# A change to a kernel

A Trainium2 kernel in raw Bass. Each change is traced through the code before it is run; then its result is given, and at the end why.

## The inputs

From the reference program:

~~~python
kernel_name = 'mk_decoder_preln_d1_seqx_r4_2eb16f'
~~~

The reference program's inputs, by name, type and shape:

~~~text
x: float32 [4, 512, 1024]
ctx_1024: float32 [4, 64, 256]
mask_SxS2_ff0: float32 [512, 64]
L0_attn_Wq: float32 [1024, 1024]
L0_attn_bq: float32 [1024]
L0_attn_Wk: float32 [512, 1024]
L0_attn_bk: float32 [512]
L0_attn_Wv: float32 [512, 1024]
L0_attn_bv: float32 [512]
L0_ffn_gate_q: int32 [3584, 1024]
L0_ffn_gate_absmax: float32 [57344]
L0_ffn_up_q: int32 [3584, 1024]
L0_ffn_up_absmax: float32 [57344]
L0_ffn_down_q: int32 [1024, 3584]
L0_ffn_down_absmax: float32 [57344]
~~~

## The kernel

This version passes the check below. Parts that the changes do not touch are left out, as marked.

~~~python
import math
import numpy as np
import concourse.bass as bass
from concourse import mybir
from collections import namedtuple
from contextlib import ExitStack
FP32 = mybir.dt.float32
FP16 = mybir.dt.float16
BF16 = mybir.dt.bfloat16
INT32 = mybir.dt.int32
ALU = mybir.AluOpType
ACT = mybir.ActivationFunctionType
AX_X = mybir.AxisListType.X
B, T, C = 4, 512, 1024
H, KV, D = 32, 16, 32
TC, KVX = 64, 8
M = 3584
P = 128
CT = C // P
QT = T // P
RT = B * QT
UNITS = KV // 4
PAIRS = 4
CHUNKS = 5
MC = M // P
GROUPS = MC // 2
HALF = 512
# ... lines 28 to 44 left out
    view = words if dt == FP32 else words.bitcast(dt)
    names = "abcde"[:len(shape) - 1]
    return view.rearrange(f"p ({' '.join(names)}) -> p {' '.join(names)}", **dict(zip(names, shape[1:])))
class Memory:
# ... lines 49 to 55 stand in the diff
            self.taken += words
            return shaped(arena[:, self.taken - words:self.taken], shape, dt)
        self.x2T = carve([P, 2, CT, P], FP16)
        self.s32 = carve([P, 2, HALF], FP32)
        self.o32 = carve([P, 2, QT, 2, D], FP32)
        self.k_raw = carve([P, KVX, TC], FP32)
        self.k_cut = carve([P, 2, KVX, TC], FP16)
        self.p_h = carve([P, 2, CHUNKS, HALF], FP16)
        self.kx_h = carve([P, KVX, 4 * TC], FP16)
        self.kx_l = carve([P, KVX, 4 * TC], FP16)
        self.ox32 = carve([P, 2, 8, D], FP32)
        self.v_raw = carve([P, KVX, D], FP32)
# ... lines 68 to 82 stand in the diff
        self.ident_b = sb("ident_b", [P, P], BF16)
        self.mask_qk = sb("mask_qk", [P, P], BF16)
        self.mask_kq = sb("mask_kq", [P, P], BF16)
        small = sb("small", [P, 3 * UNITS + 3], FP32)
        self.bias_qk = small[:, 0:3 * UNITS].rearrange("p (u k) -> p u k", k=3)
        self.minus_half, self.above, self.below = [small[:, 3 * UNITS + n:3 * UNITS + n + 1] for n in range(3)]
        self.vx_l = sb("vx_l", [P, KVX, 2 * (D + 1)], FP16)
        self.x_unit = sb("x_unit", [P, 2, QT, 2, P], FP32)
        self.x_row = sb("x_row", [P, 2, C], FP32)
        self.xT = sb("xT", [P, QT, 2, CT, P], FP16)
        self.x1T = sb("x1T", [P, 2, CT, P], FP16)
        self.xn = sb("xn", [P, 2, C], FP32)
# ... lines 95 to 100 stand in the diff
        self.bank = [self.ps[:, i, :] for i in range(8)]
        units = [self.x_unit[:, n, :, :, :].rearrange("p q a r -> p (q a r)") for n in range(2)]
        self.last_row = [self.x_row[:, 0, :]] + units + [self.x_row[:, 1, :]]
        self.feed_homes(arena)
    def feed_homes(self, arena):
        def flat(buf, dims):
            return buf[:].rearrange(f"p {dims} -> p ({dims})")
        def pieces(buf, size):
            return [buf[:, at:at + size] for at in range(0, buf.shape[1], size)]
# ... lines 110 to 114 left out
        p_h, p_l = [[buf[:, b, 1:CHUNKS, :].rearrange("p k n -> p (k n)").bitcast(FP32) for b in range(2)]
                    for buf in (self.p_h, self.p_l)]
        unit = [self.x_unit[:, n, :, :, :].rearrange("p q a r -> p (q a r)") for n in range(2)]
        block = 2 * KT * HALF
# ... lines 119 to 122 left out
        self.fx1 = arena[:, 0:4 * strip].bitcast(FP16).rearrange("p (j m a c n) -> p j m a c n", j=4, m=7, a=2, c=KT)
        self.copies = x1T.bitcast(FP32).rearrange("p (n t) -> p n t", n=2)
        self.sums = [[self.proj32[:, n, :] for n in range(2)] + pieces(nat, HALF),
                     pieces(k_rows.bitcast(FP32), HALF) + [q_rows[:, 14 * HALF:16 * HALF].bitcast(FP32)]]
        units = pieces(q_rows, 2 * HALF) + pieces(k_rows, 2 * HALF) + pieces(x1T, 2 * HALF)
        self.fw = [[at.rearrange("p (a n) -> p a n", a=2) for at in units[7 * n:7 * n + 7]] for n in range(2)]
        self.codes = flat(self.proj32, "a t").bitcast(INT32).rearrange("p (a t) -> p a t", a=2)
        self.scales = nat[:, 0:2 * HALF].rearrange("p (a t) -> p a t", a=2)
        held = pieces(w_l[:, 3 * block:4 * block].bitcast(FP32), HALF) + [nat[:, 2 * HALF:3 * HALF]]
        self.line_first, self.line = held + [p_l[1][:, 0:HALF]], held + [self.p32[:, 2, :]]
        self.quarter_first = pieces(p_h[0], HALF) + pieces(p_h[1], HALF)
        self.quarter = pieces(xT[:, block:2 * block].bitcast(FP32), HALF)
        self.w_sum_first, self.w_sum = pieces(p_l[0], HALF), [self.p32[:, n, :] for n in range(2)]
        self.c32 = self.x_row[:, 0, :].rearrange("p (n t) -> p n t", n=2)
        self.h32 = pieces(xT[:, 0:block].bitcast(FP32), HALF) + pieces(unit[0], HALF) + pieces(unit[1], HALF)
        self.h_box = flat(self.xn, "n c")[:, 0:3 * HALF].bitcast(FP16).rearrange("p (s q a n) -> p s q a n", s=3, q=4, a=2)
        self.quarter_early = flat(self.xn, "n c")[:, 3 * HALF:4 * HALF]
        self.down = [self.x_row[:, 1, :].bitcast(FP16)] + pieces(q_rows[:, 0:4 * C], 2 * C) + pieces(w_h, 2 * C) \
# ... lines 141 to 144 left out
        self.y = [arena[:, C * r:C * r + C] for r in range(14)] + [xT[:, 0:block].bitcast(FP32)[:, C * r:C * r + C]
                                                                    for r in range(2)]
class Feed:
# ... lines 148 to 160 left out
    SUM_OF = {M2: (0, 1, ALU.add), M1: (2, 1, ALU.add), M6: (0, 2, ALU.subtract), M5: (2, 3, ALU.add),
              M7: (3, 1, ALU.subtract)}
# ... lines 163 to 168 left out
    def __init__(self, nc, ctx, t, dram):
        def sb(name, shape, dt):
            return ctx.enter_context(nc.sbuf_tensor(name, shape, dt))
        def sem(name):
# ... lines 173 to 179 stand in the diff
        self.pair_stat = sem("pair_stat")
        self.pair_root = sem("pair_root")
        self.pair_xn = sem("pair_xn")
        self.pair_turned = sem("pair_turned")
# ... lines 184 to 219 left out
        for which in range(1 if j >= self.SET else 2):
            src = self.dram["x2"][2 * (j // 4) + which, P * (j % 4):P * (j % 4) + P, :]
            sp.dma_start(self.row(j, which), src).then_inc(self.pair_loaded[j % 2], 16)
    def stat(self, dve, j, last_ready=None):
        dve.wait_ge(self.pair_loaded[j % 2], 32 * (j // 2 + 1) if j < self.SET else 64 + 16 * ((j - self.SET) // 2 + 1))
        for which in range(2):
# ... lines 226 to 228 left out
            for half in range(2):
                self.nc.vector.bn_stats(self.stats[:, which, half, :], row[:, HALF * half:HALF * half + HALF])\
# ... lines 231 to 241 left out
    def normal(self, dve, j):
# ... lines 243 to 245 left out
        for which in range(2):
            row = self.row(j, which)
            self.nc.vector.tensor_scalar(row, row, self.mean_var[:, j % 2, which, 0:1],
                                         self.rstd[:, j % 2, which:which + 1], ALU.subtract, ALU.mult)\
                .then_inc(self.pair_xn, 1)
    def turn(self, pe, j, phase):
# ... lines 252 to 258 left out
        for dst, (which, half) in zip(self.turned_banks(j), (((0, 0), (1, 1)), ((1, 0), (0, 1)))[phase]):
            for c in range(self.KT):
                at = P * (self.KT * half + c)
                mm = self.nc.tensor.transpose(self.t.bank[dst][:, P * c:P * c + P], self.row(j, which)[:, at:at + P],
                                              self.t.ident[:, :])
            mm.then_inc(self.pair_turned, 1)
# ... lines 265 to 302 left out
        at = [self.down_tile(d) for d in range(len(self.EARLY))]
        return at.index(t) if t in at else None
# ... lines 305 to 371 left out
    def subtract(self, dve, t):
# ... lines 373 to 413 left out
    def cut_low(self, pool, k, m):
        pool.wait_ge(self.w_high, 7 * k + self.CUT_AT[m] + 1)
        self.nc.gpsimd.tensor_tensor(self.t.fw[k % 2][m][:, 1, :], self.w_source(k, m), self.t.fw[k % 2][m][:, 0, :],
                                     ALU.subtract).then_inc(self.w_low, 1)
Rest = namedtuple("Rest", "banks_free arena_free scores_done scores_turned row_done")
def attention(nc, ctx, block, t, feed, dram):
    def sb(name, shape, dt):
        return ctx.enter_context(nc.sbuf_tensor(name, shape, dt))
# ... lines 422 to 438 left out
    p32 = t.p32
    p_h = t.p_h
    p_l = t.p_l
# ... lines 442 to 457 left out
    bank = t.bank
    S_BANK, PROJ_BANK, T_BANK, O_BANK, XO_BANK = 0, 2, 4, 6, 7
    MAX_COL = 264
    S_OF, T_OF = (0, 0, 1, 0, 1), (0, 1, 0, 1, 1)
    XS_OF, XT_OF = 1, 0
    zeroed = sem("zeroed")
    selected = sem("selected")
# ... lines 465 to 497 left out
    v_low = sem("v_low")
# ... lines 499 to 502 left out
    max_out = sem("max_out")
    max_stacked = [sem(f"max_stacked{i}") for i in range(2)]
    t_scored = sem("t_scored")
    t_exp = sem("t_exp")
    p_high = sem("p_high")
    p_low = sem("p_low")
    o_done = sem("o_done")
    o_recip = sem("o_recip")
    o_read = sem("o_read")
# ... lines 512 to 525 left out
    NP = UNITS * PAIRS
    NS = B * NP
    NU = B * UNITS
    NX = QT * 4
# ... lines 530 to 538 stand in the diff
        return kind_in(s - 1) if k == 0 else None
    def v_cut_in(s):
        for u in ((s + 2) // 4, (s + 3) // 4):
            if 0 <= u < NU and s == PAIRS * u - 2:
# ... lines 543 to 566 left out
    def turn_bank(s):
        return T_BANK + 1 if s == TO - 1 else PROJ_BANK + 1 - s % 2
# ... lines 569 to 580 left out
    LS_BANK, LT_BANK, LO_BANK, LN_BANK = 0, 5, 4, 1
# ... lines 582 to 610 left out
    def t_place(hh, kt, qt):
        if kt == 0:
            return hh, P * qt
        if kt == 1:
            return 2 + hh, P + P * (qt - 1)
        if kt == 2:
            return 4, 256 * hh + P * (qt - 2)
        return 2 + hh, 0
    @block.sync
    def _(sp):
# ... lines 621 to 646 left out
        def store_x1(u):
            sp.wait_ge(o_added, PAIRS * (u + 1))
# ... lines 649 to 676 left out
        def stack_rows(u, kind):
            if kind == 0 and u >= 2:
                sp.wait_ge(t_scored, CHUNKS * PAIRS * (u - 1))
# ... lines 680 to 689 left out
        def stack_max(m):
            u, half = m // 2, m % 2
            sp.wait_ge(max_out, m + 1)
# ... lines 693 to 792 left out
        for s in range(0, TO):
            step(s)
            if s == NS + 1:
# ... lines 796 to 809 left out
        for j in range(2):
            rows, cols = slice(TC * j, TC * j + TC), slice((D + 1) * j, (D + 1) * j + D)
            sp.dma_start(t.vx_last[rows, :, cols], dram["ctx_v"][B - 1, :, :].rearrange("t (g d) -> t g d", d=D))\
# ... lines 813 to 836 left out
    def _(pool):
# ... lines 838 to 841 left out
        def low_part(f):
            n, k = f // CHUNKS, f % CHUNKS
            pool.wait_ge(p_high, f + 1)
            nc.gpsimd.tensor_tensor(p_l[:, n % 2, k, :], p32[:, f % 3, :], p_h[:, n % 2, k, :],
                                    ALU.subtract).then_inc(p_low, 1)
        def add_pair(n):
            u, j = n // PAIRS, n % PAIRS
            if j == 0:
                pool.wait_ge(x_loaded[u % 2], 16 * QT * (u // 2 + 1))
            pool.wait_ge(o_read, n + 1)
            x = x_unit[:, u % 2, :, :, D * j:D * j + D]
            nc.gpsimd.tensor_tensor(x, o32[:, n % 2, :, :, :], x, ALU.add).then_inc(o_added, 1)
        def shift(x, s):
            pool.wait_ge(x_topped, x + 1)
            s = s.rearrange("p (a t) -> p a t", t=TC)
            nc.gpsimd.tensor_tensor(s, s, s_top[:, x % 4, :].unsqueeze(2).broadcast_to([P, 8, TC]), ALU.subtract)\
# ... lines 858 to 860 left out
            pool.wait_ge(x_read, x + 1)
            cols = row[:, 8 * D * (n % 4):8 * D * (n % 4 + 1)]
            nc.gpsimd.tensor_tensor(cols, ox32[:, x % 2, :, :].rearrange("p a d -> p (a d)"), cols, ALU.add)\
                .then_inc(x_added, 1)
# ... lines 865 to 885 stand in the diff
                add_cross(y, x_row[:, x1_slot(y % NX // 4), :])
            pair_lows(s, 1)
        def pair_lows(s, at):
            for j, lows in ((pair_in(s - 2), ((5, 6), ())), (pair_in(s - 1), ((2, 3), (4,))), (pair_in(s), ((), (0, 1)))):
# ... lines 890 to 892 left out
        def first_weights(n):
            if n in (3, 5, 7, 9):
                if n == 3:
                    pool.wait_ge(o_done, NS)
# ... lines 897 to 908 left out
        pool.wait_ge(zeroed, 4)
        nc.gpsimd.affine_select(out=t.ident[:, :], in_=t.ident[:, :], compare_op=ALU.not_equal, fill=1.0, base=0,
                                pattern=[[-1, P]], channel_multiplier=1).then_inc(selected, 1)
# ... lines 912 to 918 stand in the diff
        nc.gpsimd.affine_select(out=t.ident_b[:, :], in_=t.ident_b[:, :], compare_op=ALU.not_equal, fill=1.0,
                                base=0, pattern=[[-1, P]], channel_multiplier=1).then_inc(selected, 1)
        nc.gpsimd.affine_select(out=t.mask_qk[:, :], in_=t.mask_qk[:, :], compare_op=ALU.is_ge, fill=NEG, base=0,
# ... lines 922 to 935 stand in the diff
        ln_root(LN_AT["cross", B - 1, 1])
        pool.wait_ge(v_out, NU)
        pool.wait_ge(o_done, NS)
        nc.gpsimd.memset(t.vx_last, 0.0).then_inc(last_cleared, 1)
        for j in range(2):
            pool.wait_ge(last_cleared, 1 + j)
            nc.gpsimd.memset(t.vx_last[TC * j:TC * j + TC, :, (D + 1) * j + D:(D + 1) * j + D + 1], 1.0)\
                .then_inc(last_cleared, 1)
        pool.wait_ge(last_cleared, 3)
        for n in range(NX + 3):
            x = LATE_X + n
            if n < NX:
                shift(x, p32[:, x % 3, :])
# ... lines 949 to 962 left out
    def _(pe):
        turned_in = {PROJ_BANK: 0, PROJ_BANK + 1: 0, LN_BANK: 0, T_BANK + 1: 0}
# ... lines 965 to 972 left out
        def ln_turn(at, half, dst, free=()):
# ... lines 974 to 981 left out
            for c in range(4):
                mm = nc.tensor.transpose(bank[dst][:, P * c:P * c + P],
                                         xn[:, xn_slot(*what), P * (4 * half + c):P * (4 * half + c + 1)],
                                         t.ident[:, :])
            mm.then_inc(ln_turned, 1)
# ... lines 987 to 990 left out
        def project(q, piece):
            u, kind = q // 4, q % 4
            b, g = u // UNITS, u % UNITS
            dst = bank[PROJ_BANK + q % 2]
            cols = slice(HALF * g + P * kind, HALF * g + P * kind + P)
            if piece == 0:
# ... lines 997 to 999 left out
                elif q % NP == 0:
# ... lines 1001 to 1004 left out
            if q % NP == 0 and b > 0:
# ... lines 1006 to 1009 left out
                for c in range(CT // 2 * (piece % 2), CT // 2 * (piece % 2 + 1)):
                    for m, (w, half) in enumerate(((t.w_h, 0), (t.w_h, 1), (t.w_l, 0))):
                        mm = nc.tensor.matmul(dst[:, rows], w[:, c, cols], xT[:, first:first + 2, half, c, :],
                                              start=(c == 0 and m == 0), stop=(c == CT - 1 and m == 2))
            elif kind < 3:
                for c in (2 * piece, 2 * piece + 1):
                    if b == 0 and kind == 0:
                        pe.wait_ge(w_low, 4 * g + piece + 1)
                    for m, (w, half) in enumerate(((t.w_h, 0), (t.w_h, 1), (t.w_l, 0))):
                        mm = nc.tensor.matmul(dst[:, :], w[:, c, cols], xT[:, :, half, c, :],
                                              start=(c == 0 and m == 0), stop=(c == CT - 1 and m == 2))
            else:
                rows = slice(P * piece, P * piece + P)
                for c in range(CT):
                    for m, (w, half) in enumerate(((t.w_h, 0), (t.w_h, 1), (t.w_l, 0))):
                        mm = nc.tensor.matmul(dst[:, rows], xT[:, piece, half, c, :], w[:, c, cols],
                                              start=(c == 0 and m == 0), stop=(c == CT - 1 and m == 2))
                if q % NP == NP - 1 and piece < 3:
                    mm.then_inc(x_used, 1)
            if piece == 3:
                mm.then_inc(proj_done, 1)
        def score(n, k):
            u, j = n // PAIRS, n % PAIRS
# ... lines 1033 to 1039 left out
            else:
                free = (CHUNKS * (n - 1) + 4, CHUNKS * n + 1, CHUNKS * n, CHUNKS * n + 2, CHUNKS * n + 3)[k]
                if free > 0:
                    pe.wait_ge(maxed, free)
            dst = bank[S_BANK + S_OF[k]]
            for col, hh, qt, keys in score_parts(k):
                nc.tensor.matmul(dst[:, col:col + keys], t.q_rows[0:96, u % 2, 2 * j + hh, P * qt:P * qt + P],
                                 t.k_rows[0:96, u % 2, j, 0:keys], start=True, stop=False)
                mm = nc.tensor.matmul(dst[:, col + P * qt:col + P * qt + P], t.ident_b[:, :], t.mask_qk[:, :],
                                      start=False, stop=True)
            mm.then_inc(scored, 1)
        def turn_max(m):
            half = m % 2
            pe.wait_ge(rows_maxed, 4 * (m + 1))
            if m >= 1:
                pe.wait_ge(max_out, m)
                pe.wait_ge(o_read, 2 * m - 1)
            nc.tensor.transpose(bank[O_BANK][0:PAIRS * QT, MAX_COL:MAX_COL + P],
                                row_max[:, 2 * half:2 * half + 2, :, :].rearrange("p j a q -> p (j a q)"),
                                t.ident[:, :]).then_inc(max_turned, 1)
        def t_score(n, k):
            u, j = n // PAIRS, n % PAIRS
# ... lines 1062 to 1066 left out
            else:
                free = (CHUNKS * (n - 1) + 3, CHUNKS * n, CHUNKS * n + 1, CHUNKS * n + 2, CHUNKS * n + 4)[k]
                if free > 0:
                    pe.wait_ge(t_exp, free)
            dst = bank[T_BANK + T_OF[k]]
            for col, hh, kt in t_parts(k):
                nc.tensor.matmul(dst[:, col:col + T - P * kt], t.k_rows[0:97, u % 2, j, P * kt:P * kt + P],
                                 t.q_rows[0:97, u % 2, 2 * j + hh, P * kt:T], start=True, stop=False)
# ... lines 1075 to 1080 stand in the diff
                pe.wait_ge(v_low, u + 1)
            pe.wait_ge(p_low, CHUNKS * (n + 1))
            pe.wait_ge(max_out, min(n // 2 + (n % 2), NS // 2 - 1) + 1)
            if n >= 1:
                pe.wait_ge(o_read, n)
            for qt in range(QT):
                for hh in range(2):
                    col = (D + 1) * (2 * qt + hh)
                    for kt in range(qt + 1):
# ... lines 1090 to 1096 stand in the diff
                        nc.tensor.matmul(out[:, col:col + D], high, v[:, D + 1:2 * D + 1],
                                         start=False, stop=False)
                        mm = nc.tensor.matmul(out[:, col:col + D + 1], low, v[:, 0:D + 1],
                                              start=False, stop=(kt == qt))
            mm.then_inc(o_done, 1)
        def x_score(x, dst, turned):
# ... lines 1103 to 1105 left out
            for part in range(2):
                g = 2 * (n % 4) + part
                for i, (half, k) in enumerate(((0, t.kx_h), (1, t.kx_h), (0, t.kx_l))):
                    mm = nc.tensor.matmul(bank[dst][:, 256 * part:256 * part + 256],
                                          turned[:, half, g, :], k[:, g, :], start=(i == 0), stop=(i == 2))
            mm.then_inc(x_scored, 1)
        def x_turn(x, dst, e):
            pe.wait_ge(x_exp, x + 1)
            for i in range(4):
                mm = nc.tensor.transpose(bank[dst][:, P * i:P * i + P], e[:, P * i:P * i + P], t.ident[:, :])
            mm.then_inc(x_turned, 1)
        def x_weigh(x, dst, high, low):
# ... lines 1118 to 1121 left out
            W = 2 * (D + 1)
            for i in range(4):
                g = 2 * (n % 4) + i // 2
                for m, (p, v) in enumerate(((high, t.vx_h), (high, t.vx_l), (low, t.vx_h))):
                    mm = nc.tensor.matmul(bank[dst][:, W * i:W * i + W], p[:, P * i:P * i + P],
                                          v[:, g, :], start=(m == 0), stop=(m == 2))
            mm.then_inc(x_done, 1)
        def last_weigh(x):
# ... lines 1130 to 1134 left out
            W = 2 * (D + 1)
            for i in range(4):
                g = 2 * (n % 4) + i // 2
                mm = nc.tensor.matmul(bank[LO_BANK][:, W * i:W * i + W], t.px_last[:, x % 2, P * i:P * i + P],
                                      t.vx_last[:, g, :], start=True, stop=True)
            mm.then_inc(x_done, 1)
        def step(s):
# ... lines 1142 to 1145 left out
            for k in range(CHUNKS):
                if 0 <= s + 2 < NS:
                    score(s + 2, k)
                f = 5 * s + k - 3
                if 0 <= f < CHUNKS * NS:
                    t_score(f // CHUNKS, f % CHUNKS)
                if k == 0 and x is not None:
                    if x % 4 == 0:
                        pe.wait_ge(ln_low, 2 * LN_AT["cross", x // NX, x % NX // 4] + 2)
                    if s + 1 < NS:
                        pe.wait_ge(maxed, CHUNKS * (s + 2))
# ... lines 1157 to 1159 left out
                if k == 1:
                    if s % 2 == 0 and 0 <= s < NS:
                        turn_max(s // 2)
                    if y is not None:
                        pe.wait_ge(t_exp, min(CHUNKS * (s - 1) + 3, CHUNKS * NS))
                        if y >= 1:
                            pe.wait_ge(x_low, y)
                        x_turn(y, T_BANK + XT_OF, s32[:, y % 2, :])
                if turn_in(s) and k in (1, 3):
                    at = LN_AT[turn_in(s)]
                    free = (t_exp, CHUNKS * NS) if s == TO - 1 else kind_read(min(s - 1 - FROM, NP * B - 1 - (s + 1) % 2))
                    ln_turn(at, k // 2, turn_bank(s), (free,))
                if pair_in(s) is not None and k in (1, 3):
                    pair_turn(pair_in(s), k // 2)
                if k == 3 and y is not None:
                    if y >= 1:
# ... lines 1176 to 1182 stand in the diff
            pe.wait_ge(x_low, LATE_X - 1)
            x_turn(LATE_X - 1, T_BANK + XT_OF, s32[:, (LATE_X - 1) % 2, :])
            for n in range(NX + 2):
                x = LATE_X + n
                if n < NX:
# ... lines 1188 to 1190 left out
                    if n == 0:
                        pe.wait_ge(maxed, CHUNKS * NS)
# ... lines 1193 to 1198 left out
                if 1 <= n <= NX:
                    if n >= 2:
                        pe.wait_ge(x_high, x - 1)
                    x_turn(x - 1, LT_BANK, p32[:, (x - 1) % 3, :])
# ... lines 1203 to 1205 left out
                for at, half in late_halves(n):
                    ln_turn(LN_AT[at], half, LN_BANK, ((x_masked, LATE_X), (maxed, CHUNKS * NS)))
                if n in (11, 12, 15, 16):
                    feed.turn(pe, 4 + n // 15, (n + 1) % 2 if n >= 15 else n - 11)
        pe.wait_ge(selected, 1)
        for i in range(4):
            for half in range(2):
# ... lines 1213 to 1219 stand in the diff
    def _(act):
        def cut_w(n):
            act.wait_ge(w_loaded[n % 4], 16 * (n // 4 + 1))
            g, c = n // 4, 2 * (n % 4)
            nc.scalar.activation(t.w_h[:, c:c + 2, HALF * g:HALF * g + HALF], w_raw[n % 4], ACT.Copy,
                                 scale=W_SCALE).then_inc(w_high, 1)
        def ln_high_part(at, half, src, dst):
            act.wait_ge(ln_turned, 2 * at + half + 1)
            nc.scalar.activation(dst[:, 0, 4 * half:4 * half + 4, :],
                                 bank[src][:, :].rearrange("p (c n) -> p c n", n=P), ACT.Copy)\
# ... lines 1230 to 1233 left out
        def turn_high(s, half):
# ... lines 1235 to 1239 left out
            elif half == 0 and what == "cross" and b == B - 1:
                act.wait_ge(proj_done, NP * B)
            elif half == 0 and what == "cross" and NX * b + 4 * i > 0:
                act.wait_ge(x_scored, NX * b + 4 * i)
            ln_high_part(LN_AT[what, b, i], half, turn_bank(s), turned_into(what, b, i))
        def proj_part(q):
            u, kind = q // 4, q % 4
            act.wait_ge(proj_done, q + 1)
            if q >= 2:
                if kind == 1:
                    if u >= 1:
                        act.wait_ge(v_low, u)
# ... lines 1252 to 1254 left out
            nc.scalar.activation(proj32[:, q % 2, :], bank[PROJ_BANK + q % 2][:, :], ACT.Identity,
# ... lines 1256 to 1260 left out
            if u >= 1:
                act.wait_ge(nat_stored[kind], 16 * u)
            nc.scalar.activation(nat[:, kind, 0, :], proj32[:, q % 2, :], ACT.Copy).then_inc(proj_high, 1)
        def v_part(u):
# ... lines 1265 to 1271 stand in the diff
            half = m % 2
            act.wait_ge(max_turned, m + 1)
            if m >= 2:
                act.wait_ge(max_stacked[half], 16 * (m // 2))
            nc.scalar.activation(neg_max[:, half, :], bank[O_BANK][0:PAIRS * QT, MAX_COL:MAX_COL + P],
# ... lines 1277 to 1285 stand in the diff
            act.wait_ge(t_exp, f + 1)
            if k == 0 and n >= 2:
                act.wait_ge(o_done, n - 1)
            nc.scalar.activation(p_h[:, n % 2, k, :], p32[:, f % 3, :], ACT.Copy).then_inc(p_high, 1)
        def x_exps(x, e):
            act.wait_ge(x_shifted, x + 1)
            nc.scalar.activation(e, e, ACT.Exp).then_inc(x_exp, 1)
        def x_high_part(x, src, high):
            act.wait_ge(x_turned, x + 1)
            nc.scalar.activation(high, bank[src][:, :], ACT.Copy).then_inc(x_high, 1)
        def step(s):
            x, y = cross_in(s), crossed(s - 1 - X_LAG, s)
            late = None
            for k in range(CHUNKS):
                f = 5 * s + k - 3
                if 0 <= f < CHUNKS * NS:
                    exps(f)
                if k == 1 and s % 2 == 0 and 0 <= s < NS:
# ... lines 1304 to 1312 stand in the diff
                late = kind_out(s, k)
                if late is not None and late % 4 == 3:
                    late = None
                if late is not None:
# ... lines 1317 to 1324 left out
                if k == 1 and y is not None:
                    if y >= 1:
                        act.wait_ge(x_done, y)
                    x_high_part(y, T_BANK + XT_OF, px_h)
# ... lines 1329 to 1341 left out
        def first_weights(n):
            if 0 <= n < 8:
                if n == 0:
                    act.wait_ge(feed.pair_turned, 16)
                    act.wait_ge(o_done, NS)
                    act.wait_ge(o_read, NS)
                    act.wait_ge(x_read, LATE_X)
                feed.draw(act, n // 2, n % 2)
            for m in {6: (M2,), 7: (M4,), 8: (M1, M3), 9: (M6,), 10: (M5,), 11: (M7,)}.get(n, ()):
                if n == 6:
                    act.wait_ge(t_scored, CHUNKS * NS)
# ... lines 1353 to 1355 left out
        cut_w(0)
        row_high(QT - 1)
        for n in range(1, 4):
            cut_w(n)
# ... lines 1360 to 1366 stand in the diff
                    cut_w(4 + 2 * (s - FROM) + n)
        act.wait_ge(x_done, LATE_X - 1)
        x_high_part(LATE_X - 1, T_BANK + XT_OF, px_h)
        for n in range(5, 7):
            feed.x_cut_high(act, feed.SET - 1, n)
        for n in range(NX + 2):
            x = LATE_X + n
            if 1 <= n <= NX:
                if n == 1:
                    act.wait_ge(o_done, NS)
                if n >= 3:
                    act.wait_ge(x_done, x - 2)
                x_high_part(x - 1, LT_BANK, t.px_last[:, (x - 1) % 2, :])
            if n < NX:
                x_exps(x, p32[:, x % 3, :])
# ... lines 1382 to 1386 left out
            if n == 12:
                act.wait_ge(x_done, LATE_X)
                act.wait_ge(o_added, NS)
# ... lines 1390 to 1394 left out
    def _(dve):
        def cut_w(n):
            g, c = n // 4, 2 * (n % 4)
            cols = (slice(None), slice(c, c + 2), slice(HALF * g, HALF * g + HALF))
            dve.wait_ge(w_high, n + 1)
            nc.vector.scalar_tensor_tensor(t.w_l[cols], w_raw[n % 4], W_SCALE, t.w_h[cols],
                                           ALU.mult, ALU.subtract).then_inc(w_low, 1)
        def cut_context(c, part):
# ... lines 1403 to 1414 left out
            if part == 2:
                dve.wait_ge(ctx_high, 2 * c + 2)
                nc.vector.tensor_tensor(k_cut[:, 1, :, :], k_raw[:, :, :], k_cut[:, 0, :, :], ALU.subtract)\
                    .then_inc(ctx_low, 1)
            if part == 3:
                nc.vector.tensor_tensor(v_cut[:, 1, :, :], v_raw[:, :, :], v_cut[:, 0, :, :], ALU.subtract)\
                    .then_inc(ctx_low, 1)
        def ln_stats(at, row):
            s = at % 4
            for half in range(2):
                nc.vector.bn_stats(stats[:, at % 2, half, :], row[:, HALF * half:HALF * half + HALF])\
# ... lines 1426 to 1431 left out
        def ln_normal(at, row):
# ... lines 1433 to 1438 left out
            nc.vector.tensor_scalar(xn[:, slot, :], row, mean_var[:, s, 0:1], rstd[:, s:s + 1],
                                    ALU.subtract, ALU.mult).then_inc(ln_xn, 1)
        def ln_low_part(at, half, src, dst):
            dve.wait_ge(ln_high, 2 * at + half + 1)
            cols = slice(4 * half, 4 * half + 4)
            nc.vector.tensor_tensor(dst[:, 1, cols, :], bank[src][:, :].rearrange("p (c n) -> p c n", n=P),
                                    dst[:, 0, cols, :], ALU.subtract).then_inc(ln_low, 1)
# ... lines 1446 to 1453 left out
        def turn_stats(at):
# ... lines 1455 to 1457 left out
            elif b == B - 1:
# ... lines 1459 to 1462 left out
        def nat_low(q):
            u, kind = q // 4, q % 4
            dve.wait_ge(proj_high, 3 * u + kind + 1)
            nc.vector.tensor_tensor(nat[:, kind, 1, :], proj32[:, q % 2, :], nat[:, kind, 0, :],
                                    ALU.subtract).then_inc(proj_low, 1)
        def v_biased(u):
# ... lines 1469 to 1471 left out
            bias = t.bias_v[:, P * g:P * g + P].unsqueeze(1).broadcast_to([P, QT, P])
            nc.vector.scalar_tensor_tensor(proj32[:, 1, :].rearrange("p (q n) -> p q n", n=P),
                                           bank[PROJ_BANK + 1][:, :].rearrange("p (q n) -> p q n", n=P),
# ... lines 1475 to 1483 stand in the diff
                                 bank[S_BANK + S_OF[k]][:, :].rearrange("p (a n) -> p a n", n=P), AX_X)\
                .then_inc(maxed, 1)
        def row_maxima(m):
            half = m % 2
            dve.wait_ge(maxed, CHUNKS * 2 * (m + 1))
# ... lines 1489 to 1497 left out
        def pair_out(n):
            dve.wait_ge(o_done, n + 1)
            out = bank[O_BANK][:, 0:(D + 1) * 2 * QT].rearrange("p (s d) -> p s d", d=D + 1)
# ... lines 1501 to 1504 left out
            nc.vector.tensor_tensor(o32[:, n % 2, :, :, :].rearrange("p q a d -> p (q a) d"), out[:, :, 0:D],
                                    r_sum[:, n % 2, :].unsqueeze(2).broadcast_to([P, 2 * QT, D]), ALU.mult)\
                .then_inc(o_read, 1)
        def x_soft(x, src, s):
            s = s.rearrange("p (a t) -> p a t", t=TC)
            dve.wait_ge(x_scored, x + 1)
            nc.vector.tensor_tensor(s, bank[src][:, :].rearrange("p (a t) -> p a t", t=TC),
# ... lines 1512 to 1515 left out
        def x_low_part(x, src, high, low):
            dve.wait_ge(x_high, x + 1)
            nc.vector.tensor_tensor(low, bank[src][:, :], high, ALU.subtract).then_inc(x_low, 1)
        def x_out(x, src):
            dve.wait_ge(x_done, x + 1)
            out = bank[src][:, 0:(D + 1) * 8].rearrange("p (s d) -> p s d", d=D + 1)
# ... lines 1522 to 1528 left out
        def step(s):
# ... lines 1530 to 1532 left out
            for k in range(CHUNKS):
                if 0 <= s + 2 < NS:
                    maximum(s + 2, k)
                if k == 0:
                    if 2 <= s <= NS + 1:
# ... lines 1538 to 1548 left out
                if k == 2:
                    if v_cut_in(s) is not None:
                        v_low_part(v_cut_in(s))
                    if y is not None:
                        x_low_part(y, T_BANK + XT_OF, px_h, px_l)
# ... lines 1554 to 1565 left out
                if j is not None and k in (2, 4):
                    if j == 0 and k == 2:
                        dve.wait_ge(v_low, NU)
# ... lines 1569 to 1574 left out
            if s % 2 == 1 and 0 <= s + 1 < NS:
# ... lines 1576 to 1601 left out
        for s in range(FROM, TO):
            step(s)
            if s < 0:
# ... lines 1605 to 1611 stand in the diff
                x_low_part(LATE_X - 1, T_BANK + XT_OF, px_h, px_l)
            for at, half in late_halves(n - 1):
                ln_low_part(LN_AT[at], half, LN_BANK, xT[:, at[2], :, :, :])
            if 0 <= n < NX:
                if n >= 3:
                    dve.wait_ge(x_turned, x - 2)
                x_soft(x, LS_BANK, p32[:, x % 3, :])
# ... lines 1619 to 1637 left out
            if 1 <= n <= 8:
                at = (n - 1) // 2
                if n == 2:
                    dve.wait_ge(o_done, NS)
                feed.greater(dve, at, range(4) if n % 2 else range(4, 6))
                if n % 2 == 0:
                    feed.subtract(dve, at)
# ... lines 1645 to 1659 left out
def feed_forward(nc, ctx, block, t, feed, rest, dram):
# ... lines 1661 to 1758 left out
        for at in range(6, 8):
# ... lines 1760 to 1789 left out
    def _(pool):
        def down_low(at):
# ... lines 1792 to 1795 left out
            nc.gpsimd.tensor_tensor(d[:, 1, cols], feed.quarter(at), d[:, 0, cols], ALU.subtract).then_inc(d_low, 1)
        def hidden_low(n):
            box = h_box[:, n % BOXES, :, :, :]
            pool.wait_ge(h_high, n + 1)
            nc.gpsimd.tensor_tensor(box[:, :, 1, :], h_at(n)[2].rearrange("p (q t) -> p q t", t=P), box[:, :, 0, :],
                                    ALU.subtract).then_inc(h_low, 1)
# ... lines 1802 to 1861 left out
        for n, at in enumerate(LATE):
# ... lines 1863 to 1867 left out
    def _(pe):
        def multiply(s, m):
# ... lines 1870 to 1884 left out
            for n in range(3 * KT):
                c = n // 3
                w, x = ((0, 0), (0, 1), (1, 0))[n % 3]
                mm = nc.tensor.matmul(out, t.fw[k % 2][m][:, w, P * c:P * c + P], feed.x_of(nb, m, x, c),
                                      start=(n == 0 and m in (M1, M2, M3, M6)),
                                      stop=(n == 3 * KT - 1), skip_group_check=m in (M4, M5, M7))
            mm.then_inc(product, 1)
# ... lines 1892 to 1901 left out
        def down(idx):
# ... lines 1903 to 1911 left out
            for n, chunk in enumerate(range(SLAB_AT[s], SLAB_AT[s + 1])):
# ... lines 1913 to 1915 left out
                for m, (h, w) in enumerate(((0, 0), (0, 1), (1, 0))):
                    for half in range(2):
                        mm = nc.tensor.matmul(ps[:, 2 * (idx % 3) + half, :], hT[:, n, h, :],
                                              d[:, w, HALF * half:HALF * half + HALF],
                                              start=(n == 0 and m == 0), stop=(n == SLABS[s] - 1 and m == 2))
            mm.then_inc(down_done, 1)
# ... lines 1922 to 2044 left out
        for before, at in zip(LATE, LATE[1:]):
# ... lines 2046 to 2050 left out
    def _(dve):
        def differ(s):
            dve.wait_ge(product, 7 * s + POS[M3] + 1)
            dve.wait_ge(copied, 2 * s + 1)
            nc.vector.tensor_tensor(c32(s, 1), ps_bank(s, 2), c32(s, 1), ALU.subtract).then_inc(differed, 1)
# ... lines 2056 to 2158 left out
def kernel(x, ctx_1024, mask_SxS2_ff0, L0_attn_Wq, L0_attn_bq, L0_attn_Wk, L0_attn_bk, L0_attn_Wv, L0_attn_bv,
# ... lines 2160 to 2196 left out
    dram["xT"] = nc.dram_tensor("xT_parts", [2, QT, P, 2 * C], FP16, kind="Internal").ap()
# ... lines 2198 to 2203 left out
~~~

## The check

Each version is built for the chip and then run in the instruction-level simulator with its race detector on. The run must end, and the outputs must be finite and agree with the reference within bounds. A version can fail by a data race, a semaphore race, a deadlock, NaN or inf, wrong values, a read of memory that it has not written, or a refusal by the build. The simulator fills memory that was never written with NaN and refuses most reads of bytes that still belong to an earlier tile.

## Change 1, to the kernel above

~~~diff
--- before.py
+++ after.py
@@ -49,7 +49,7 @@
     def __init__(self, nc, ctx):
         def sb(name, shape, dt):
             return ctx.enter_context(nc.sbuf_tensor(name, shape, dt))
-        arena = sb("arena", [P, 14360], FP32)
+        arena = sb("arena", [P, 14376], FP32)
         self.taken = 0
         def carve(shape, dt):
             words = math.prod(shape[1:]) * (4 if dt == FP32 else 2) // 4
@@ -68,15 +68,18 @@
         self.v_cut = carve([P, 2, KVX, D], FP16)
         self.px_h = carve([P, HALF], FP16)
         self.px_l = carve([P, HALF], FP16)
-        self.v_parts = carve([P, 2, QT, PAIRS, 2 * D + 1], FP16)
+        values = carve([P, 2, QT * PAIRS * (D + 1)], FP32)
+        self.v32 = values.rearrange("p b (q j n) -> p b q j n", q=QT, j=PAIRS)
+        self.v_parts = [values[:, b, 0:QT * PAIRS * (2 * D + 1) // 2].bitcast(FP16)
+                        .rearrange("p (q j n) -> p q j n", q=QT, j=PAIRS) for b in range(2)]
         self.mask = carve([P, QT, TC], FP32)
         self.vx_h = carve([P, KVX, 2 * (D + 1)], FP16)
         self.p_l = carve([P, 2, CHUNKS, HALF], FP16)
         self.bias_v = carve([P, KV * D], FP32)
-        self.vx_last = arena[:, 13336:13336 + KVX * 2 * (D + 1)].rearrange("p (g n) -> p g n", g=KVX)
-        self.px_last = self.v_parts[:].rearrange("p b q j n -> p (b q j n)")[:, 0:4 * HALF].bitcast(FP32) \
-            .rearrange("p (b n) -> p b n", b=2)
+        self.vx_last = arena[:, 13352:13352 + KVX * 2 * (D + 1)].rearrange("p (g n) -> p g n", g=KVX)
+        self.px_last = values.rearrange("p b n -> p (b n)")[:, 0:2 * HALF].rearrange("p (b n) -> p b n", b=2)
         self.f_stats = arena[:, 14336:14360].rearrange("p (w h n) -> p w h n", w=2, h=2)
+        self.f_moments = arena[:, 14360:14376].rearrange("p (b w n) -> p b w n", b=2, w=2)
         self.w_h = sb("w_h", [P, CT, 4 * HALF], FP16)
         self.w_l = sb("w_l", [P, CT, 4 * HALF], FP16)
         self.ident = sb("ident", [P, P], FP32)
@@ -95,6 +98,9 @@
         self.proj32 = sb("proj32", [P, 2, T], FP32)
         self.nat = sb("nat", [P, 3, 2, T], FP16)
         self.p32 = sb("p32", [P, 3, HALF], FP32)
+        self.p_ring = [self.p32[:, n, :] for n in range(3)] \
+            + [buf[:].rearrange("p b k n -> p (b k n)").bitcast(FP32)[:, HALF * k:HALF * k + HALF]
+               for buf in (self.p_h, self.p_l) for k in range(CHUNKS)]
         self.q_rows = sb("q_rows", [P, 2, 2 * PAIRS, T], FP16)
         self.k_rows = sb("k_rows", [P, 2, PAIRS, T], FP16)
         self.ps = ctx.enter_context(nc.psum_tensor("ps", [P, 8, HALF], FP32))
@@ -173,7 +179,7 @@
             return ctx.enter_context(nc.semaphore(name))
         self.nc, self.t, self.dram = nc, t, dram
         self.stats = t.f_stats
-        moments = sb("f_moments", [P, 2, 2, 4], FP32)
+        moments = t.f_moments
         self.mean_var, self.var_eps, self.rstd = moments[:, :, :, 0:2], moments[:, :, :, 2], moments[:, :, :, 3]
         self.pair_loaded = [sem(f"pair_loaded{i}") for i in range(2)]
         self.last_stored = [sem(f"last_stored{i}") for i in range(QT)]
@@ -530,9 +536,13 @@
     NW = UNITS * CT // 2
     FROM = -6
     X_LAG = NP + 4
+    WIDE = NS - 2 * PAIRS
     M1, M2, M3, M4, M5, M6, M7 = range(7)
     TO = NS + 4
     LATE_X = NX * (B - 1)
+    def wide_p(f):
+        n = f - CHUNKS * WIDE
+        return t.p_ring[n % len(t.p_ring)]
     def kind_in(s):
         return s - FROM if 0 <= s - FROM < NP * B else None
     def kind_out(s, k):
@@ -865,21 +875,21 @@
         def step(s):
             x = cross_in(s)
             for f in (5 * s - 4, 5 * s - 3):
-                if 0 <= f < CHUNKS * NS:
+                if 0 <= f < CHUNKS * WIDE:
                     low_part(f)
                 if f == 5 * s - 4 and 2 <= s <= NS + 1:
                     add_pair(s - 2)
             if x is not None:
                 shift(x, s32[:, x % 2, :])
             for f in (5 * s - 2, 5 * s - 1):
-                if 0 <= f < CHUNKS * NS:
+                if 0 <= f < CHUNKS * WIDE:
                     low_part(f)
             if turn_in(s + 1):
                 ln_root(LN_AT[turn_in(s + 1)])
             if pair_in(s + 1) is not None:
                 feed.root(pool, pair_in(s + 1))
             pair_lows(s, 0)
-            if 0 <= 5 * s < CHUNKS * NS:
+            if 0 <= 5 * s < CHUNKS * WIDE:
                 low_part(5 * s)
             y = crossed(s - 1 - X_LAG, s)
             if y is not None:
@@ -912,7 +922,7 @@
         for i in range(4):
             ln_root(i)
         pool.wait_ge(ln_xn, 4)
-        cleared = [t.ident_b, t.mask_qk, t.mask_kq, t.v_parts, t.kx_h, t.kx_l, t.vx_h, t.vx_l]
+        cleared = [t.ident_b, t.mask_qk, t.mask_kq, t.v32, t.kx_h, t.kx_l, t.vx_h, t.vx_l]
         for buf in cleared:
             nc.gpsimd.memset(buf[:], 0.0).then_inc(zeroed, 1)
         pool.wait_ge(zeroed, len(cleared) + 4)
@@ -922,14 +932,15 @@
                                 pattern=[[-1, P]], channel_multiplier=1).then_inc(selected, 1)
         nc.gpsimd.affine_select(out=t.mask_kq[:, :], in_=t.mask_kq[:, :], compare_op=ALU.is_ge, fill=NEG, base=0,
                                 pattern=[[1, P]], channel_multiplier=-1).then_inc(selected, 1)
-        nc.gpsimd.memset(t.v_parts[:, :, :, :, D:D + 1], 1.0).then_inc(selected, 1)
-        pool.wait_ge(selected, 5)
+        for b in range(2):
+            nc.gpsimd.memset(t.v_parts[b][:, :, :, D:D + 1], 1.0).then_inc(selected, 1)
+        pool.wait_ge(selected, 6)
         nc.gpsimd.memset(t.k_rows[96:97, :, :, :], 1.0).then_inc(selected, 1)
         for j in range(2):
-            pool.wait_ge(selected, 6 + j)
+            pool.wait_ge(selected, 7 + j)
             nc.gpsimd.memset(t.vx_h[TC * j:TC * j + TC, :, (D + 1) * j + D:(D + 1) * j + D + 1], 1.0)\
                 .then_inc(selected, 1)
-        pool.wait_ge(selected, 8)
+        pool.wait_ge(selected, 9)
         for s in range(0, TO):
             step(s)
         pair_lows(TO, 0)
@@ -1075,6 +1086,21 @@
                 mm = nc.tensor.matmul(dst[:, col:col + P], t.ident_b[:, :], t.mask_kq[:, :],
                                       start=False, stop=True)
             mm.then_inc(t_scored, 1)
+        def weigh_wide(n):
+            u, j = n // PAIRS, n % PAIRS
+            if j == 0:
+                pe.wait_ge(v_low, u + 1)
+            pe.wait_ge(t_exp, CHUNKS * (n + 1))
+            pe.wait_ge(max_out, min(n // 2 + (n % 2), NS // 2 - 1) + 1)
+            pe.wait_ge(o_read, n)
+            for qt in range(QT):
+                for hh in range(2):
+                    col = (D + 1) * (2 * qt + hh)
+                    for kt in range(qt + 1):
+                        k, at = t_place(hh, kt, qt)
+                        mm = nc.tensor.matmul(bank[O_BANK][:, col:col + D + 1], wide_p(CHUNKS * n + k)[:, at:at + P],
+                                              t.v32[:, u % 2, kt, j, :], start=(kt == 0), stop=(kt == qt))
+            mm.then_inc(o_done, 1)
         def weigh(n):
             u, j = n // PAIRS, n % PAIRS
             if j == 0:
@@ -1090,7 +1116,7 @@
                         k, at = t_place(hh, kt, qt)
                         high = p_h[:, n % 2, k, at:at + P]
                         low = p_l[:, n % 2, k, at:at + P]
-                        v = t.v_parts[:, u % 2, kt, j, :]
+                        v = t.v_parts[u % 2][:, kt, j, :]
                         out = bank[O_BANK]
                         nc.tensor.matmul(out[:, col:col + D + 1], high, v[:, 0:D + 1],
                                          start=(kt == 0), stop=False)
@@ -1176,7 +1202,7 @@
                         pe.wait_ge(x_read, y)
                     x_weigh(y, XO_BANK, px_h, px_l)
                 if k == 4 and 1 <= s <= NS:
-                    weigh(s - 1)
+                    (weigh if s - 1 < WIDE else weigh_wide)(s - 1)
                 if kind_in(s) is not None and k < 4 and s != -2:
                     project(kind_in(s), k)
         def last_cross():
@@ -1213,7 +1239,7 @@
                 ln_turn(i, half, PROJ_BANK + half)
         for s in range(FROM, TO):
             if s == -2:
-                pe.wait_ge(selected, 8)
+                pe.wait_ge(selected, 9)
             step(s)
         last_cross()
     @block.scalar
@@ -1265,7 +1291,8 @@
             act.wait_ge(v_out, u + 1)
             if u >= 2:
                 act.wait_ge(o_done, PAIRS * (u - 1))
-            nc.scalar.activation(t.v_parts[:, u % 2, :, :, 0:D],
+            values = t.v_parts[u % 2] if PAIRS * u < WIDE else t.v32[:, u % 2, :, :, :]
+            nc.scalar.activation(values[:, :, :, 0:D],
                                  proj32[:, 1, :].rearrange("p (q j d) -> p q j d", q=QT, d=D), ACT.Copy)\
                 .then_inc(v_high, 1)
         def max_rows(m):
@@ -1277,9 +1304,14 @@
                                  ACT.Copy, scale=-1.0).then_inc(max_out, 1)
         def exps(f):
             act.wait_ge(t_scored, f + 1)
-            if f >= 3:
+            n = f - CHUNKS * WIDE
+            if 3 <= f and n < 3:
                 act.wait_ge(p_low, f - 2)
-            nc.scalar.activation(p32[:, f % 3, :], bank[T_BANK + T_OF[f % CHUNKS]][:, :], ACT.Exp,
+            elif n in (3, 3 + CHUNKS):
+                act.wait_ge(o_done, WIDE)
+            elif n >= len(t.p_ring):
+                act.wait_ge(o_done, WIDE + (n - len(t.p_ring)) // CHUNKS + 1)
+            nc.scalar.activation(p32[:, f % 3, :] if n < 0 else wide_p(f), bank[T_BANK + T_OF[f % CHUNKS]][:, :], ACT.Exp,
                                  scale=SELF_SCALE).then_inc(t_exp, 1)
         def high_part(f):
             n, k = f // CHUNKS, f % CHUNKS
@@ -1304,9 +1336,9 @@
                     max_rows(s // 2)
                 if k == 1 and v_cut_in(s) is not None:
                     v_part(v_cut_in(s))
-                if k != 3 and 0 <= f - 1 < CHUNKS * NS:
+                if k != 3 and 0 <= f - 1 < CHUNKS * WIDE:
                     high_part(f - 1)
-                if k == 2 and 0 <= f < CHUNKS * NS:
+                if k == 2 and 0 <= f < CHUNKS * WIDE:
                     high_part(f)
                 if late is not None:
                     nat_part(late)
@@ -1360,7 +1392,7 @@
         act.wait_ge(small_loaded, 48)
         for s in range(FROM, TO):
             if s == -2:
-                act.wait_ge(selected, 8)
+                act.wait_ge(selected, 9)
             step(s)
             if s < 0:
                 for n in range(2):
@@ -1475,9 +1507,12 @@
                                            1.0 / W_SCALE, bias, ALU.mult, ALU.add).then_inc(v_out, 1)
         def v_low_part(u):
             dve.wait_ge(v_high, u + 1)
-            nc.vector.tensor_tensor(t.v_parts[:, u % 2, :, :, D + 1:2 * D + 1],
+            if PAIRS * u >= WIDE:
+                nc.vector.memset(t.v32[:, u % 2, :, :, D:D + 1], 1.0).then_inc(v_low, 1)
+                return
+            nc.vector.tensor_tensor(t.v_parts[u % 2][:, :, :, D + 1:2 * D + 1],
                                     proj32[:, 1, :].rearrange("p (q j d) -> p q j d", q=QT, d=D),
-                                    t.v_parts[:, u % 2, :, :, 0:D], ALU.subtract).then_inc(v_low, 1)
+                                    t.v_parts[u % 2][:, :, :, 0:D], ALU.subtract).then_inc(v_low, 1)
         def maximum(n, k):
             dve.wait_ge(scored, CHUNKS * n + k + 1)
             nc.vector.reduce_max(block_max[:, n % PAIRS, k, :],
@@ -1605,7 +1640,7 @@
                 for n in range(2):
                     cut_w(4 + 2 * (s - FROM) + n)
             if s == -1:
-                dve.wait_ge(selected, 8)
+                dve.wait_ge(selected, 9)
         for n in range(-2, NX + 4):
             x = LATE_X + n
             if n == -2:
~~~

### Trace

1. Hunks in order.
- Arena 14360 to 14376 words. `v_parts` becomes two FP16 views of FP32 `values`, with a new view `v32`. `vx_last`, `px_last` and `f_moments` are placed anew.
- `p_ring`: three p32 slots, five from `p_h`, five from `p_l`.
- `moments` takes arena bytes instead of its own tensor.
- `WIDE = NS - 2 * PAIRS` and `wide_p(f)`.
- Pool `low_part` is limited to `CHUNKS * WIDE`; `cleared` uses `v32`; the ones memset is split, so `selected` ends at 9.
- PE: new `weigh_wide`, reading the ring and `v32`; the `weigh` index changes; `selected` waits become 9.
- ACT: `v_part` destination, `exps` waits and destination, `high_part` limits.
- DVE: `v_low_part` does a memset for the late units; `selected` wait becomes 9.

2. Constants. UNITS = 4, PAIRS = 4, NP = 16, NS = 64, WIDE = 56, and CHUNKS * WIDE = 280. Wide pairs are 56 to 63, that is units 14 and 15, and wide chunks are f = 280..319, ring index n = 0..39, ring length 13.

3. Arena layout. Carves up to `px_l`: 1024+1024+512+512+512+2560+1024+1024+512+256+256+256+256 = 9728. `values` adds 1056 (10784), `mask` 256 (11040), `vx_h` 264 (11304), `p_l` 2560 (13864), `bias_v` 512 (14376). The carves fit exactly. `vx_last` is 13352..13880: the last 512 words of `p_l` and 16 of `bias_v`. Its memset follows `pool.wait_ge(v_out, NU)` and `pool.wait_ge(o_done, NS)`, which covers both earlier users.

4. Do `f_stats` (14336..14360) and `f_moments` (14360..14376) damage `bias_v`? They lie on its last 40 words, read by `v_biased` for g = 3, last at u = 15. The first statistics follow `v_low_part(15)`, which waits `v_high` 16. That wait is for the count that `v_part(15)` raises, and `v_part` needs `v_out` 16, so the last bias read is complete. `y` ends at 14 * 1024 = 14336, below both. Closed.

5. `selected`: ident, ident_b, mask_qk and mask_kq give 4, the two ones memsets 6, `k_rows` 7, the two `vx_h` memsets 8 and 9. Waits 6, 7, 8 and 9 match.

6. `v32` for unit 14, buffer 0: `v_part(14)` waits `o_done` 52, so unit 12, the previous user of that buffer, is read out. The copy writes columns 0..31. DVE waits `v_high` 15, then `memset(... D:D + 1], 1.0)` fills column 32 and increments `v_low` to 15, and `weigh_wide(56)` waits `v_low` 15. Unit 15 waits `o_done` 56 in the same way. All 33 columns are written in fp32 before the read. The two operands of the matmul are both FP32 in SBUF, 128 partitions, 33 output columns within O_BANK, which stays at 264 columns for the eight groups. Each group runs start to stop before the next one opens, so `start` clearing bits in the bank does no harm. Legal.

7. Ring slots 3..12 over `p_h` and `p_l`. Index 3 is f = 283: `elif n in (3, 3 + CHUNKS): act.wait_ge(o_done, WIDE)`. `o_done` 56 is `weigh(55)`, itself behind `p_low` 280, so all FP16 reads of both buffers are over. Indices 4..7 and 9..12 follow on the same ACT stream. No cycle: PE issues `weigh(55)` at s = 56, k = 4, and ACT reaches f = 283 at s = 57, k = 1.

8. Reuse from n = 13: f = 293 waits `o_done` 56 + 0 + 1 = 57, which is pair 56, the owner of index 0. Last, n = 39: `o_done` 56 + 26 // 5 + 1 = 62, pair 61, whose k = 1 is index 26. Correct, and `weigh_wide(56)` needs only `t_exp` 285, so nothing circles.

9. Ring slots 0..2, the handover from `f % 3`. Does n = 0 take the place that f % 3 would have given? Before the change point: f = 277 has 277 % 3 = 1, f = 278 has 2, f = 279 has 0. At the change point, `wide_p(280)` gives `n % 13 = 0`, which is `p32[:, 0, :]`. The old rule would give 280 % 3 = 1. So exps(280) overwrites the slot that exps(279) has just filled.

10. What holds exps(280) back? n = 0, so the branch `if 3 <= f and n < 3: act.wait_ge(p_low, f - 2)` waits for `p_low` 278, meaning low_part(0..277). The slot's reader is low_part(279), which raises `p_low` to 280. The wait is two short.
   For n = 1: f = 281 takes slot 1, last used by 277, wait 279, enough. For n = 2: f = 282 takes slot 2, last used by 278, wait 280, enough. Only n = 0 is wrong.

11. Does another order save it? ACT in program sequence: at s = 56, k = 2 it issues exps(279), high_part(278), high_part(279); at k = 3, exps(280). The other reader is Pool: `nc.gpsimd.tensor_tensor(p_l..., p32[:, f % 3, :], p_h...)` for f = 279, after `pool.wait_ge(p_high, f + 1)`, that is `p_high` 280, given by high_part(279). So that read can begin only once high_part(279) is done, just when exps(280) becomes next on ACT.
   The other wait of exps(280) is `t_scored` 281. PE issues t_score for f = 280 at s = 56, k = 3, where it waits for `max_stacked[0]` and `x_low` 36. The PE wait on `p_low` 280 is in weigh(55), at k = 4, later. weigh(54) needs only `p_low` 275. Neither covers low_part(279).
   Some ACT lines between k = 2 and k = 3 are left out; the printed ones there add no wait that Pool meets after low_part(279). Pool does its shift for the step before low_part(278) and low_part(279), so `x_shifted` does not cover it either.

12. Late p32 users: `x_soft(48)` writes p32 slot 0, last read by pair 63 (n = 39). DVE has done pair_out(63), behind `o_done` 64, in step 65. Closed. `px_last` at n == 1 waits `o_done` NS, and the feed's early homes in `p_h` and `p_l` wait for it on ACT, Pool and DVE.

13. Weighing. The layout, counts, units and ring reuse hold. The one fault is the seam at f = 280: ACT writes `p32[:, 0, :]` while Pool's low_part(279) reads it, with no semaphore between them. If ACT's write came early, the low part would also hold wrong numbers, but the unordered pair itself comes first under a race detector. The forecast is a data race on p32 slot 0.

Verdict before the run: it fails with a data race (chance of passing: 4 in 100).

### Result

The version failed with a data race.

~~~text
RaceCondition: Single-core race (core 0)
WRITE(p32) without proper synchronization with prior op READ(p32) which is Pool instruction #459, but this WRITE is only synchronized with Pool instructions through #456.
Prior Instruction I-1870 :  PL TensorTensor wait:S[p_high]>=280 out=[dt.float16@arena_set+27216:[[28752, 128], [1, 512]]] in=[dt.float32@p32_set:[[1536, 128], [1, 512]], dt.float16@arena_set+11776:[[28752, 128], [1, 512]]] op=AluOpType.subtract  update:S[p_low]++1
Current Instruction I-16152 : ACT Activation wait:S[p_low]>=278 out=[dt.float32@p32_set:[[1536, 128], [1, 512]]] in=[dt.float32@ps_set+2048:[[4096, 128], [1, 512]], 0, 0.17677669529663687, 0] func=ActivationFunctionType.Exp  update:S[t_exp]++1
~~~

## Trying a fix

Steps 9 and 10 found it: `exps(280)` writes `p32` slot 0 with a wait of 278, while `low_part(279)`, waiting for `p_high` 280, reads that slot and raises `p_low` to 280. The seam needs the order 1, 2, 0, since 280 % 3 is 1; this leaves each wait of `f - 2` exact.

~~~diff
--- before.py
+++ after.py
@@ -99,5 +99,5 @@
         self.nat = sb("nat", [P, 3, 2, T], FP16)
         self.p32 = sb("p32", [P, 3, HALF], FP32)
-        self.p_ring = [self.p32[:, n, :] for n in range(3)] \
+        self.p_ring = [self.p32[:, n, :] for n in (1, 2, 0)] \
             + [buf[:].rearrange("p b k n -> p (b k n)").bitcast(FP32)[:, HALF * k:HALF * k + HALF]
                for buf in (self.p_h, self.p_l) for k in range(CHUNKS)]
~~~

Chunks 280, 281 and 282 now take slots 1, 2 and 0, last read by `low_part` of 277, 278 and 279; the waits 278, 279 and 280 cover these. No wait is added, so no new cycle arises. Ring index 39 now lies in slot 1, but DVE has passed `o_done` 64 before the late `x_soft` calls. Reuse counts are by ring index and stay right. What remains is a fault the race hid, in the FP32 values or a left-out line. Chance of passing: 85 in 100.

The patched version passed the check.

The run bears out the rotated order 1, 2, 0 in the simulator; the patched version was not run on a chip. The patch cures the fault: the three chunks after the seam take slots whose readers the kept waits cover. It adds no wait and gives up nothing of the change. "The seam needs the order 1, 2, 0" is too strong: raising the wait of `exps(280)` to `p_low` 280 is another place. That DVE passes `o_done` 64 first rests partly on left-out lines.

## Why change 1 failed

The rule, from the code and message: a slot's rewrite must be ordered after every read of what the slot holds. In the kernel before the change, f and f - 3 always name one slot under `f % 3`, so `act.wait_ge(p_low, f - 2)`, which counts `low_part` up to f - 3, protected each rewrite.

On a chip (not run) the hazard remains: the Trainium skill's architecture overview calls engines independent and unsynchronised access to one memory a hazard.

The trace in hindsight. Steps 9 to 11 decided it.

Step 8 says `weigh_wide(56)` "needs only `t_exp` 285"; it also waits `v_low` 15, `max_out` 29 and `o_read` 56. The `t_exp` number is right, and the patched version, which keeps these waits, ran to its end.

Step 4 on when the first statistics run, step 11 on the ACT lines left out, and step 12 on `pair_out(63)` in step 65 rest partly on left-out lines. The pass of the patched version bears out the layout, `selected` counts, `v32` and ring reuse in the simulator.

To carry over. When a buffer rotation is re-based at a switch point, take the first chunks after the switch and check that the wait kept from the old rotation, or some other order, covers the last reader of the slot each one now writes.
